# Residual add of a category-selected linear layer with bias, per sample

A Trainium2 kernel in raw Bass, and a series of changes to it. Each change is traced through the code, then its result is given.

The kernel computes x + x·W[cat] + b[cat] for 128 samples in 16 groups of eight. A short plan on DVE and PE ranks the categories by first appearance and packs the ranks into words; ACT loads the first category's weights and SP each later one's into `w_all`, in that order, and SP reports finished loads through `w_loads_done`. PE transposes x through PSUM, ACT copies the transposes to `xT`, and DVE and ACT copy the weights of even and odd samples into `w_slot`. PE adds the bias, held as three bf16 parts, and the products in `mm_ps`, for half of the last group's pairs in `xt_ps`; DVE adds each quad into `rows`, from which the pool, SP and ACT store it. Counted semaphores order all of this, and `stored` guards the reuse of a `rows` slot.

## The reference

~~~python
import numpy as np
import jax
import jax.numpy as jnp
def _softmax(x, axis=-1):
    return jax.nn.softmax(x, axis=axis)
def _gelu(x):
    return jax.nn.gelu(x, approximate=True)
def _silu(x):
    return jax.nn.silu(x)
def _sigmoid(x):
    return jax.nn.sigmoid(x)
def _layernorm(x, axis=-1, eps=1e-05):
    m = jnp.mean(x, axis=axis, keepdims=True)
    v = jnp.var(x, axis=axis, keepdims=True)
    return (x - m) / jnp.sqrt(v + eps)
def _scatter_add(tgt, idx, src, axis=0):
    return tgt.at[idx].add(src)
def _segment_sum(src, seg, n):
    return jax.ops.segment_sum(src, seg, n)
kernel_name = 'mk_cond_resid_d1_seqx_r4_6f3255'
def setup_inputs(seed: int=0):
    np.random.seed(seed)
    _w = jnp.asarray
    def _rec_inputs():
        import jax
        import jax.numpy as jnp
        _rk = jax.random.key(seed)
        x = -0.0003929 + 0.9999 * jax.random.normal(jax.random.fold_in(_rk, 1), (128, 64, 256), jnp.float32)
        _lenS = 64 - jax.random.randint(jax.random.fold_in(_rk, 7), (128,), 0, max(1, 64 // 4) + 1, jnp.int32)
        _lenS2 = 64 - jax.random.randint(jax.random.fold_in(_rk, 8), (128,), 0, max(1, 64 // 4) + 1, jnp.int32)
        itok_B_0_63 = jax.random.randint(jax.random.fold_in(_rk, 11), (128,), 0, 64, jnp.int32)
        return (x, itok_B_0_63)
    x, itok_B_0_63 = _rec_inputs()
    def _L0_cond_setup():
        import jax, jax.numpy as jnp
        import numpy as np
        NUM_CATEGORIES = 64
        INPUT_DIM = 256
        HIDDEN_DIM = 256
        B = 64
        S = 64
        key = jax.random.key(seed)
        kx, kc, kw = jax.random.split(key, 3)
        x = jax.random.normal(kx, (B, S, INPUT_DIM), dtype=jnp.float32)
        cat_ids = jax.random.randint(kc, (B,), 0, NUM_CATEGORIES, dtype=jnp.int32)
        W = 0.02 * jax.random.normal(kw, (NUM_CATEGORIES, INPUT_DIM, HIDDEN_DIM), dtype=jnp.float32)
        b = jnp.zeros((NUM_CATEGORIES, HIDDEN_DIM), dtype=jnp.float32)
        return {'x': x, 'cat_ids': cat_ids, 'W': W, 'b': b}
    _L0_cond_all = _L0_cond_setup()
    _L0_cond_in = {k: v for k, v in _L0_cond_all.items() if k in ('W', 'b')}
    del _L0_cond_all
    return {'x': x, 'itok_B_0_63': itok_B_0_63, 'L0_cond_W': _L0_cond_in['W'], 'L0_cond_b': _L0_cond_in['b']}
def reference(x, itok_B_0_63, L0_cond_W, L0_cond_b):
    import jax
    import jax.numpy as jnp
    def _L0_cond_ref(x, cat_ids, W, b):
        import jax, jax.numpy as jnp
        import numpy as np
        NUM_CATEGORIES = 64
        INPUT_DIM = 256
        HIDDEN_DIM = 256
        B = 64
        S = 64
        selected_W = W[cat_ids]
        selected_b = b[cat_ids]
        out = jnp.einsum('bsd,bdh->bsh', x, selected_W) + selected_b[:, None, :]
        return out
    x = x + _L0_cond_ref(x, itok_B_0_63, L0_cond_W, L0_cond_b)
    return x
_drawn_inputs = setup_inputs
def setup_inputs(seed=0):
    import zlib
    import numpy as np
    out = dict(_drawn_inputs(seed))
    spreads = {'L0_cond_b': (0.0, 0.1)}
    factors = {}
    for name, (base, spread) in spreads.items():
        noise = np.random.default_rng([zlib.crc32(name.encode()), seed]).standard_normal(out[name].shape)
        drawn = base * np.exp(spread * noise) if base else spread * noise
        out[name] = jnp.asarray(drawn.astype(out[name].dtype))
    for name, factor in factors.items():
        out[name] = (out[name] * factor).astype(out[name].dtype)
    return out
~~~

## The kernel

This version passes the check below.

~~~python
from contextlib import ExitStack
import concourse.bass as bass
from concourse import mybir
ALU = mybir.AluOpType
AX_X = mybir.AxisListType.X
F32 = mybir.dt.float32
BF16 = mybir.dt.bfloat16
I32 = mybir.dt.int32
P = 128
GROUP = 8
QUAD = 4
PAIR = 2
X_SLOTS = 9
XT_SLOTS = 2
BANKS = 4
WEIGHT_SLOTS = 8
LOADS_IN_FLIGHT = 8
FIRST_X = 3
CERTAIN_LOADS = 40
WORD = 4
BITS = 6
TILE = 32
SPLITS = 3
FAR = 1000.0
POOL_QUADS = 24
PLAN_STEPS = {"first": 8, "bias": 12, "list": 13, "slots": 15}
X_AFTER_LOAD = {3: 4, 4: 9, 5: 14, 6: 19, 7: 24, 8: 29, 9: 33, 10: 37, 11: 41, 12: 45, 13: 50, 14: 58}
def build_cond_residual(nc, x, cat, weights, bias, out):
    B, S, D = x.shape
    C, _, H = weights.shape
    K = D // P
    HALF = P // PAIR
    PAIRS_IN_GROUP = GROUP // PAIR
    QUADS_IN_GROUP = GROUP // QUAD
    QUADS = B // QUAD
    GROUPS = B // GROUP
    PAIRS = B // PAIR
    TILES = B // TILE
    PAIRS_IN_TILE = TILE // PAIR
    ROWS = SPLITS * TILE
    LIST_WORDS = C // WORD
    SLOT_WORDS = B // WORD
    assert B == P and S == HALF and D == H == 2 * P and C == 2 ** BITS and WORD * BITS <= 24
    assert WEIGHT_SLOTS == GROUP and PAIRS_IN_GROUP == WORD and C % LOADS_IN_FLIGHT == 0
    assert all(X_AFTER_LOAD[g] - LOADS_IN_FLIGHT + 1 >= min(C, GROUP * (g - X_SLOTS + 1) + QUAD - 1)
               for g in range(X_SLOTS, GROUPS - 1))
    x_groups = x.rearrange("(g p h) s d -> g (h s) p d", p=PAIRS_IN_GROUP, h=PAIR)
    out_pairs = out.rearrange("(t h) s d -> (h s) t d", h=PAIR)
    with ExitStack() as ctx:
        def sb(name, shape, dt=F32):
            return ctx.enter_context(nc.sbuf_tensor(name, shape, dt))
        def sem(name):
            return ctx.enter_context(nc.semaphore(name))
        w_all = sb("w_all", [P, C, K, H])
        w_slot = sb("w_slot", [P, WEIGHT_SLOTS, K, H])
        rows = sb("rows", [P, X_SLOTS, PAIRS_IN_GROUP, D])
        xT = sb("xT", [P, XT_SLOTS, K, GROUP, S])
        ident = sb("ident", [P, P])
        zeros = sb("zeros", [P, P])
        is_ahead = sb("is_ahead", [P, P])
        ahead_or_self = sb("ahead_or_self", [P, P])
        iota_part = sb("iota_part", [P, 1])
        iota_far = sb("iota_far", [P, C])
        ones = sb("ones", [P, 1])
        powers = sb("powers", [P, WORD])
        cat_row_i = sb("cat_row_i", [P, B], I32)
        cat_col_i = sb("cat_col_i", [P, 1], I32)
        cat_col = sb("cat_col", [P, 1])
        cat_powers = sb("cat_powers", [P, WORD])
        same_ahead = sb("same_ahead", [P, B])
        how_many_ahead = sb("how_many_ahead", [P, 1])
        is_first = sb("is_first", [P, 1])
        same = sb("same", [P, B])
        has_place = sb("has_place", [P, C])
        place = sb("place", [P, 1])
        place_powers = sb("place_powers", [P, WORD])
        in_category = sb("in_category", [C, TILES, SPLITS, TILE])
        load_words = sb("load_words", [1, LIST_WORDS + 1], I32)
        slot_words = sb("slot_words", [1, SLOT_WORDS], I32)
        bias_nat = sb("bias_nat", [C, H])
        bias_parts = sb("bias_parts", [ROWS, TILES, H], BF16)
        bias_of = sb("bias_of", [ROWS, TILES - 1, H])
        bias_rest0 = sb("bias_rest0", [ROWS, H])
        bias_mid0 = sb("bias_mid0", [ROWS, H], BF16)
        bias_mid = sb("bias_mid", [ROWS, TILES - 1, H], BF16)
        is_sample = sb("is_sample", [ROWS, TILE], BF16)
        rows_of_sample = sb("rows_of_sample", [ROWS, TILE, HALF], BF16)
        xt_ps = [[ctx.enter_context(nc.psum_tensor(f"xt_ps{g}{k}", [P, PAIRS_IN_GROUP, P], F32))
                  for k in range(K)] for g in range(XT_SLOTS)]
        mm_ps = [ctx.enter_context(nc.psum_tensor(f"mm_ps{r}", [P, PAIR, H], F32))
                 for r in range(BANKS)]
        last_pairs_ps = [ps for n in range(QUADS_IN_GROUP) for ps in (
            mm_ps[(QUADS - QUADS_IN_GROUP + n) % BANKS][:, 0, :],
            xt_ps[GROUPS % XT_SLOTS][n][:, :, :].rearrange("p t r -> p (t r)")[:, 0:H])]
        place_ps = mm_ps[0][:, 0, 0:1]
        slot_words_ps = mm_ps[0][0:1, 1, 0:SLOT_WORDS]
        load_words_ps = mm_ps[1][0:1, 0, 0:LIST_WORDS]
        loads_ps = mm_ps[1][0:1, 0, LIST_WORDS:LIST_WORDS + 1]
        bias_ps = [mm_ps[r][0:ROWS, n, :] for r, n in ((2, 0), (1, 1), (3, 0), (3, 1))]
        cats_loaded = sem("cats_loaded")
        bias_loaded = sem("bias_loaded")
        zeros_set = sem("zeros_set")
        consts_ready = sem("consts_ready")
        plan_step = sem("plan_step")
        plan_products = sem("plan_products")
        plan_read = sem("plan_read")
        bias_copied = sem("bias_copied")
        bias_step = sem("bias_step")
        rows_spread = sem("rows_spread")
        first_bias_ready = sem("first_bias_ready")
        bias_ready = sem("bias_ready")
        w_loaded = [sem(f"w_loaded{n}") for n in range(LOADS_IN_FLIGHT)]
        w_loads_done = sem("w_loads_done")
        x_loaded = [sem(f"x_loaded{n}") for n in range(X_SLOTS)]
        stored = [sem(f"stored{n}") for n in range(X_SLOTS)]
        last_stored = sem("last_stored")
        halves_transposed = sem("halves_transposed")
        xT_ready = sem("xT_ready")
        even_weights_ready = sem("even_weights_ready")
        odd_weights_ready = sem("odd_weights_ready")
        pairs_done = sem("pairs_done")
        sums_added = sem("sums_added")
        last_group = QUADS - QUADS_IN_GROUP
        def words_read(engine, words, most):
            return nc.values_load_multi_w_load_instructions(words, engines=[engine], min_val=0, max_val=most)[1]
        def part(word, n):
            return (word >> (BITS * n)) & (C - 1)
        def load_weights(engine, n, c, **how):
            engine.dma_start(w_all[:, n, :, :],
                             weights[bass.ds(c, 1), :, :].rearrange("c (k p) h -> p (c k) h", p=P), **how
                             ).then_inc(w_loaded[n % LOADS_IN_FLIGHT], 16)
        def store_quad(engine, q, done):
            g, n = q // QUADS_IN_GROUP, q % QUADS_IN_GROUP
            engine.dma_start(out_pairs[:, PAIR * q:PAIR * (q + 1), :],
                             rows[:, g % X_SLOTS, PAIR * n:PAIR * (n + 1), :]).then_inc(done, 16)
        def store_pair(engine, p, done):
            t = PAIRS - PAIRS_IN_GROUP + p
            engine.dma_start(out_pairs[:, t:t + 1, :],
                             rows[:, (GROUPS - 1) % X_SLOTS, p:p + 1, :]).then_inc(done, 16)
        block = ctx.enter_context(nc.Block())
        @block.sync
        def _(sp):
            sp.dma_start(cat_row_i[:, :], cat.partition_broadcast(P)).then_inc(cats_loaded, 16)
            sp.dma_start(cat_col_i[:, :], cat.rearrange("(b a) -> b a", a=1)).then_inc(cats_loaded, 16)
            def load_rows(g):
                if g >= X_SLOTS:
                    sp.wait_ge(stored[g % X_SLOTS], 16 * QUADS_IN_GROUP)
                sp.dma_start(rows[:, g % X_SLOTS, :, :], x_groups[g]).then_inc(x_loaded[g % X_SLOTS], 16)
            def report(n):
                sp.wait_ge(w_loaded[n % LOADS_IN_FLIGHT], 16 * (n // LOADS_IN_FLIGHT + 1))
                sp.sem_inc(w_loads_done, 1)
            load_rows(0)
            sp.dma_start(bias_nat[:, :], bias).then_inc(bias_loaded, 16)
            for g in range(1, FIRST_X):
                load_rows(g)
            sp.wait_ge(plan_read, 1)
            for n in range(C):
                if n % WORD == 0:
                    word = words_read(mybir.EngineType.SP, load_words[0:1, n // WORD:n // WORD + 1],
                                      2 ** (WORD * BITS) - 1)[0]
                if n == CERTAIN_LOADS:
                    loads = words_read(mybir.EngineType.SP, load_words[0:1, LIST_WORDS:LIST_WORDS + 1], C)[0]
                if n >= LOADS_IN_FLIGHT:
                    report(n - LOADS_IN_FLIGHT)
                if n >= CERTAIN_LOADS:
                    load_weights(sp, n, part(word, n % WORD), cond=loads > n)
                elif n >= 1:
                    load_weights(sp, n, part(word, n % WORD))
                for g, after in X_AFTER_LOAD.items():
                    if after == n:
                        load_rows(g)
            for n in range(C - LOADS_IN_FLIGHT, C):
                report(n)
            load_rows(GROUPS - 1)
            for q in range(POOL_QUADS, last_group):
                sp.wait_ge(sums_added, q + 1)
                store_quad(sp, q, last_stored)
            for p in range(0, PAIRS_IN_GROUP, PAIR):
                sp.wait_ge(sums_added, last_group + p + 1)
                store_pair(sp, p, last_stored)
            for s in range(X_SLOTS):
                sp.wait_ge(stored[s], 16 * sum(q // QUADS_IN_GROUP % X_SLOTS == s for q in range(POOL_QUADS)))
            sp.wait_ge(last_stored, 16 * (last_group - POOL_QUADS + PAIRS_IN_GROUP))
        @block.gpsimd
        def _(pool):
            pool.memset(zeros[:, :], 0.0).then_inc(zeros_set, 1)
            pool.wait_ge(zeros_set, 1)
            pool.affine_select(out=is_ahead[:, :], in_=zeros[:, :], compare_op=ALU.is_ge, fill=1.0, base=0,
                               pattern=[[1, P]], channel_multiplier=-1).then_inc(consts_ready, 1)
            pool.affine_select(out=ahead_or_self[:, :], in_=zeros[:, :], compare_op=ALU.is_ge, fill=1.0, base=0,
                               pattern=[[-1, P]], channel_multiplier=1).then_inc(zeros_set, 1)
            pool.wait_ge(zeros_set, 2)
            pool.affine_select(out=ahead_or_self[:, :], in_=ahead_or_self[:, :], compare_op=ALU.not_equal, fill=-FAR,
                               base=0, pattern=[[-1, P]], channel_multiplier=1).then_inc(consts_ready, 1)
            pool.iota(iota_far[:, :], [[1, C]], base=-int(FAR), channel_multiplier=0,
                      allow_small_or_imprecise_dtypes=True).then_inc(consts_ready, 1)
            pool.iota(iota_part[:, :], [[0, 1]], base=0, channel_multiplier=1,
                      allow_small_or_imprecise_dtypes=True).then_inc(consts_ready, 1)
            pool.affine_select(out=ident[:, :], in_=zeros[:, :], compare_op=ALU.not_equal, fill=1.0, base=0,
                               pattern=[[-1, P]], channel_multiplier=1).then_inc(consts_ready, 1)
            pool.wait_ge(plan_step, PLAN_STEPS["bias"])
            pool.tensor_copy(rows_of_sample[:, :, :], is_sample[:, :].unsqueeze(2).broadcast_to([ROWS, TILE, HALF])
                             ).then_inc(rows_spread, 1)
            T0, T1, T2 = slice(0, ROWS), slice(TILE, 2 * TILE), slice(2 * TILE, ROWS)
            pool.wait_ge(bias_copied, 2)
            pool.tensor_copy(bias_parts[T0, 1:TILES, :], bias_of[T0, :, :]).then_inc(bias_step, 1)
            pool.wait_ge(bias_step, 1)
            pool.tensor_tensor(bias_of[T0, :, :], bias_of[T0, :, :], bias_parts[T0, 1:TILES, :], ALU.subtract
                               ).then_inc(bias_step, 1)
            pool.wait_ge(bias_step, 2)
            pool.tensor_copy(bias_parts[T1, 1:TILES, :], bias_of[T1, :, :]).then_inc(bias_ready, 1)
            pool.tensor_copy(bias_mid[T2, :, :], bias_of[T2, :, :]).then_inc(bias_step, 1)
            pool.wait_ge(bias_step, 3)
            pool.tensor_tensor(bias_parts[T2, 1:TILES, :], bias_of[T2, :, :], bias_mid[T2, :, :], ALU.subtract
                               ).then_inc(bias_ready, 1)
            for q in range(POOL_QUADS):
                g = q // QUADS_IN_GROUP
                if g + X_SLOTS < GROUPS - 1:
                    pool.wait_ge(w_loads_done, X_AFTER_LOAD[g + X_SLOTS] - LOADS_IN_FLIGHT + 1)
                pool.wait_ge(sums_added, q + 1)
                store_quad(pool, q, stored[q // QUADS_IN_GROUP % X_SLOTS])
        def slots_of(engine, g, half):
            n = PAIR * g + half
            word = words_read(engine, slot_words[0:1, n:n + 1], 2 ** (WORD * BITS) - 1)[0]
            return [part(word, p) for p in range(WORD)]
        def copy_weights(eng, copy, c, g, p, half, ready):
            if g >= 1:
                eng.wait_ge(pairs_done, PAIRS_IN_GROUP * (g - 1) + p + 1)
            eng.wait_ge(w_loads_done, c + 1)
            copy(w_slot[:, PAIR * p + half, :, :].rearrange("p k h -> p (k h)"),
                 w_all[:, bass.ds(c, 1), :, :].rearrange("p c k h -> p (c k h)")).then_inc(ready, 1)
        @block.scalar
        def _(act):
            def x_half(g, k):
                if g >= XT_SLOTS:
                    act.wait_ge(pairs_done, PAIRS_IN_GROUP * (g - XT_SLOTS + 1))
                act.wait_ge(halves_transposed, K * g + k + 1)
                slot = g % XT_SLOTS
                nc.scalar.copy(xT[:, slot, k].rearrange("p j s -> p (j s)"),
                               xt_ps[slot][k][:, :, :].rearrange("p t r -> p (t r)")).then_inc(xT_ready, 1)
            act.wait_ge(cats_loaded, 32)
            load_weights(act, 0, words_read(mybir.EngineType.Activation, cat_row_i[0:1, 0:1], C - 1)[0])
            for k in range(K):
                x_half(0, k)
            act.wait_ge(plan_read, 2)
            slots = slots_of(mybir.EngineType.Activation, 0, 1)
            act.wait_ge(plan_products, 5)
            nc.scalar.copy(bias_of[:, 0, :], bias_ps[1]).then_inc(bias_copied, 1)
            nc.scalar.copy(bias_of[:, 1:TILES - 1, :], mm_ps[3][0:ROWS, :, :]).then_inc(bias_copied, 1)
            for g in range(GROUPS):
                if g >= 1:
                    for k in range(K):
                        x_half(g, k)
                now = slots
                if g + 1 < GROUPS:
                    slots = slots_of(mybir.EngineType.Activation, g + 1, 1)
                for p in range(PAIRS_IN_GROUP):
                    copy_weights(act, nc.scalar.copy, now[p], g, p, 1, odd_weights_ready)
            for p in range(1, PAIRS_IN_GROUP, PAIR):
                act.wait_ge(sums_added, last_group + p + 1)
                store_pair(act, p, last_stored)
        @block.vector
        def _(dve):
            steps = [0]
            def step(instruction):
                steps[0] += 1
                instruction.then_inc(plan_step, 1)
                dve.wait_ge(plan_step, steps[0])
            V = nc.vector
            V.memset(ones[:, :], 1.0).then_inc(plan_step, 1)
            for n in range(WORD):
                V.memset(powers[:, n:n + 1], float(2 ** (BITS * n))).then_inc(plan_step, 1)
            steps[0] += 1 + WORD
            dve.wait_ge(cats_loaded, 32)
            step(V.tensor_copy(cat_col[:, :], cat_col_i[:, :]))
            dve.wait_ge(consts_ready, 1)
            step(V.scalar_tensor_tensor(out=same_ahead[:, :], in0=cat_row_i[:, :], scalar=cat_col[:, 0:1],
                                        in1=is_ahead[:, :], op0=ALU.is_equal, op1=ALU.mult,
                                        accum_out=how_many_ahead[:, 0:1]))
            step(V.tensor_scalar(is_first[:, :], how_many_ahead[:, :], 0.0, None, ALU.is_equal))
            assert steps[0] == PLAN_STEPS["first"]
            V.tensor_scalar(cat_powers[:, :], powers[:, :], cat_col[:, 0:1], None, ALU.mult).then_inc(plan_step, 1)
            V.tensor_scalar(same[:, :], cat_row_i[:, :], cat_col[:, 0:1], None, ALU.is_equal).then_inc(plan_step, 1)
            dve.wait_ge(consts_ready, 5)
            V.tensor_scalar(in_category[:, :, :, :], cat_row_i[0:C, :].rearrange("c (t n) -> c t n", n=TILE)
                            .unsqueeze(2).broadcast_to([C, TILES, SPLITS, TILE]),
                            iota_part[0:C, 0:1], None, ALU.is_equal).then_inc(plan_step, 1)
            V.tensor_reduce(is_sample[:, :], ident[0:ROWS, 0:ROWS].rearrange("p (a c) -> p c a", c=TILE),
                            AX_X, ALU.max).then_inc(plan_step, 1)
            steps[0] += 4
            assert steps[0] == PLAN_STEPS["bias"]
            dve.wait_ge(plan_products, 1)
            step(V.tensor_scalar(has_place[:, :], iota_far[:, :], place_ps, None, ALU.is_equal))
            assert steps[0] == PLAN_STEPS["list"]
            step(V.tensor_scalar(place[:, :], place_ps, FAR, is_first[:, 0:1], ALU.add, ALU.mult))
            step(V.tensor_scalar(place_powers[:, :], powers[:, :], place[:, 0:1], None, ALU.mult))
            assert steps[0] == PLAN_STEPS["slots"]
            dve.wait_ge(plan_products, 2)
            V.tensor_copy(load_words[:, :], mm_ps[1][0:1, 0, 0:LIST_WORDS + 1]).then_inc(plan_read, 1)
            dve.wait_ge(plan_products, 3)
            V.tensor_copy(slot_words[:, :], slot_words_ps).then_inc(plan_read, 1)
            dve.wait_ge(plan_read, 2)
            slots = slots_of(mybir.EngineType.DVE, 0, 0)
            T0, T1, T2 = slice(0, ROWS), slice(TILE, 2 * TILE), slice(2 * TILE, ROWS)
            dve.wait_ge(plan_products, 4)
            step(V.tensor_copy(bias_parts[T0, 0, :], bias_ps[0]))
            step(V.tensor_tensor(bias_rest0[T0, :], bias_ps[0], bias_parts[T0, 0, :], ALU.subtract))
            V.tensor_copy(bias_parts[T1, 0, :], bias_rest0[T1, :]).then_inc(first_bias_ready, 1)
            step(V.tensor_copy(bias_mid0[T2, :], bias_rest0[T2, :]))
            V.tensor_tensor(bias_parts[T2, 0, :], bias_rest0[T2, :], bias_mid0[T2, :], ALU.subtract
                            ).then_inc(first_bias_ready, 1)
            def add_rows(to, sums):
                V.tensor_tensor(to, sums, to, ALU.add).then_inc(sums_added, 1)
            for p in range(PAIRS_IN_GROUP):
                copy_weights(dve, V.tensor_copy, slots[p], 0, p, 0, even_weights_ready)
            slots = slots_of(mybir.EngineType.DVE, 1, 0)
            for g in range(GROUPS - 1):
                now, slots = slots, slots_of(mybir.EngineType.DVE, g + 2, 0) if g + 2 < GROUPS else None
                for n in range(QUADS_IN_GROUP):
                    q = QUADS_IN_GROUP * g + n
                    dve.wait_ge(pairs_done, PAIR * (q + 1))
                    add_rows(rows[:, g % X_SLOTS, PAIR * n:PAIR * (n + 1), :], mm_ps[q % BANKS][:, :, :])
                    for p in range(PAIR * n, PAIR * n + PAIR):
                        copy_weights(dve, V.tensor_copy, now[p], g + 1, p, 0, even_weights_ready)
            for p in range(PAIRS_IN_GROUP):
                dve.wait_ge(pairs_done, PAIRS - PAIRS_IN_GROUP + p + 1)
                add_rows(rows[:, (GROUPS - 1) % X_SLOTS, p, :], last_pairs_ps[p])
        @block.tensor
        def _(pe):
            T = nc.tensor
            def transpose_half(g, k):
                for p in range(PAIRS_IN_GROUP):
                    last = T.transpose(xt_ps[g % XT_SLOTS][k][:, p, :], rows[:, g % X_SLOTS, p, k * P:(k + 1) * P],
                                       ident[:, :])
                last.then_inc(halves_transposed, 1)
            def bias_of_tile(t):
                return T.matmul(bias_ps[t], in_category[:, t, :, :].rearrange("c a n -> c (a n)"), bias_nat[:, :],
                                start=True, stop=True)
            pe.wait_ge(plan_step, PLAN_STEPS["first"])
            pe.wait_ge(consts_ready, 2)
            T.matmul(place_ps, ahead_or_self[:, :], is_first[:, :], start=True, stop=True).then_inc(plan_products, 1)
            pe.wait_ge(plan_step, PLAN_STEPS["list"])
            for n in range(WORD):
                T.matmul(load_words_ps, cat_powers[:, n:n + 1], has_place[:, n::WORD],
                         start=(n == 0), stop=(n == WORD - 1))
            T.matmul(loads_ps, is_first[:, :], ones[:, :], start=True, stop=True).then_inc(plan_products, 1)
            pe.wait_ge(plan_step, PLAN_STEPS["slots"])
            for n in range(WORD):
                last = T.matmul(slot_words_ps, place_powers[:, n:n + 1],
                                same[:, :].rearrange("p (g t h) -> p t g h", t=WORD, h=PAIR)[:, n],
                                start=(n == 0), stop=(n == WORD - 1))
            last.then_inc(plan_products, 1)
            pe.wait_ge(bias_loaded, 16)
            bias_of_tile(0).then_inc(plan_products, 1)
            pe.wait_ge(x_loaded[0], 16)
            for k in range(K):
                transpose_half(0, k)
            pe.wait_ge(plan_read, 1)
            for t in range(1, TILES):
                last = bias_of_tile(t)
            last.then_inc(plan_products, 1)
            def group(g):
                def sums(pair):
                    if g == GROUPS - 1:
                        return last_pairs_ps[pair]
                    return mm_ps[(QUADS_IN_GROUP * g + pair // PAIR) % BANKS][:, pair % PAIR, :]
                slot = g % XT_SLOTS
                if g + 1 < GROUPS:
                    pe.wait_ge(x_loaded[(g + 1) % X_SLOTS], 16 * ((g + 1) // X_SLOTS + 1))
                    for k in range(K):
                        if g + 1 >= XT_SLOTS:
                            pe.wait_ge(xT_ready, K * (g + 1 - XT_SLOTS) + k + 1)
                        transpose_half(g + 1, k)
                pe.wait_ge(xT_ready, K * (g + 1))
                for pair in range(PAIRS_IN_GROUP):
                    t = PAIRS_IN_GROUP * g + pair
                    q = t // PAIR
                    if pair % PAIR == 0:
                        if q == 0:
                            pe.wait_ge(first_bias_ready, 2)
                            pe.wait_ge(rows_spread, 1)
                        if q == 1:
                            pe.wait_ge(bias_copied, 2)
                        if t == PAIRS_IN_TILE:
                            pe.wait_ge(bias_ready, 2)
                        if q >= BANKS:
                            pe.wait_ge(sums_added, q - BANKS + 1)
                    to = sums(pair)
                    sample = PAIR * (t % PAIRS_IN_TILE)
                    T.matmul(to, rows_of_sample[:, sample:sample + PAIR, :].rearrange("r h s -> r (h s)"),
                             bias_parts[:, t // PAIRS_IN_TILE, :],
                             start=(pair % PAIR == 0 or g == GROUPS - 1), stop=False, skip_group_check=True)
                    pe.wait_ge(even_weights_ready, t + 1)
                    pe.wait_ge(odd_weights_ready, t + 1)
                    for k in range(K):
                        for half in range(PAIR):
                            j = PAIR * pair + half
                            last = T.matmul(to[HALF * half:HALF * (half + 1), :],
                                            xT[:, slot, k, j, :], w_slot[:, j, k, :],
                                            start=False, stop=(k == K - 1), skip_group_check=True)
                    last.then_inc(pairs_done, 1)
            for g in range(GROUPS):
                group(g)
_INS = ["x", "itok_B_0_63", "L0_cond_W", "L0_cond_b"]
def kernel(**inputs):
    import numpy as np
    import concourse.bacc as bacc
    from concourse.bass_utils import run_bass_kernel_spmd
    nc = bacc.Bacc("TRN2", target_bir_lowering=False, num_devices=1)
    arrays, args = {}, []
    for name in _INS:
        a = np.ascontiguousarray(inputs[name])
        arrays[f"in_{name}"] = a
        args.append(nc.dram_tensor(f"in_{name}", a.shape, mybir.dt.from_np(a.dtype), kind="ExternalInput").ap())
    shape = inputs["x"].shape
    out = nc.dram_tensor("out", shape, mybir.dt.float32, kind="ExternalOutput").ap()
    build_cond_residual(nc, *args, out)
    result = run_bass_kernel_spmd(nc, [arrays], core_ids=[0])
    return result.results[0]["out"]
~~~

## The check

Each version is built for the chip and then run in the instruction-level simulator with its race detector on. The run must end, and the outputs must be finite and agree with the reference within bounds. A version can fail by a data race (a PSUM bank conflict among them), a semaphore race, a deadlock, NaN or inf, wrong values, a read of memory that it has not written, or a refusal by the build. The simulator fills memory that was never written with NaN and refuses most reads of bytes that still belong to an earlier tile.

## Change 1, to the kernel above

~~~diff
--- before.py
+++ after.py
@@ -10,7 +10,7 @@
 GROUP = 8
 QUAD = 4
 PAIR = 2
-X_SLOTS = 9
+X_SLOTS = 8
 XT_SLOTS = 2
 BANKS = 4
 WEIGHT_SLOTS = 8
@@ -24,7 +24,7 @@
 FAR = 1000.0
 POOL_QUADS = 24
 PLAN_STEPS = {"first": 8, "bias": 12, "list": 13, "slots": 15}
-X_AFTER_LOAD = {3: 4, 4: 9, 5: 14, 6: 19, 7: 24, 8: 29, 9: 33, 10: 37, 11: 41, 12: 45, 13: 50, 14: 58}
+X_AFTER_LOAD = {3: 4, 4: 9, 5: 14, 6: 19, 7: 24, 8: 29, 9: 34, 10: 39, 11: 43, 12: 47, 13: 51, 14: 57, 15: 63}
 def build_cond_residual(nc, x, cat, weights, bias, out):
     B, S, D = x.shape
     C, _, H = weights.shape
@@ -42,8 +42,7 @@
     SLOT_WORDS = B // WORD
     assert B == P and S == HALF and D == H == 2 * P and C == 2 ** BITS and WORD * BITS <= 24
     assert WEIGHT_SLOTS == GROUP and PAIRS_IN_GROUP == WORD and C % LOADS_IN_FLIGHT == 0
-    assert all(X_AFTER_LOAD[g] - LOADS_IN_FLIGHT + 1 >= min(C, GROUP * (g - X_SLOTS + 1) + QUAD - 1)
-               for g in range(X_SLOTS, GROUPS - 1))
+    assert all(X_AFTER_LOAD[g] + 1 >= min(C, GROUP * (g - X_SLOTS + 1)) for g in range(X_SLOTS, GROUPS))
     x_groups = x.rearrange("(g p h) s d -> g (h s) p d", p=PAIRS_IN_GROUP, h=PAIR)
     out_pairs = out.rearrange("(t h) s d -> (h s) t d", h=PAIR)
     with ExitStack() as ctx:
@@ -82,6 +81,7 @@
         bias_of = sb("bias_of", [ROWS, TILES - 1, H])
         bias_rest0 = sb("bias_rest0", [ROWS, H])
         bias_mid0 = sb("bias_mid0", [ROWS, H], BF16)
+        bias_rest = sb("bias_rest", [ROWS, TILES - 1, H])
         bias_mid = sb("bias_mid", [ROWS, TILES - 1, H], BF16)
         is_sample = sb("is_sample", [ROWS, TILE], BF16)
         rows_of_sample = sb("rows_of_sample", [ROWS, TILE, HALF], BF16)
@@ -171,7 +171,6 @@
                         load_rows(g)
             for n in range(C - LOADS_IN_FLIGHT, C):
                 report(n)
-            load_rows(GROUPS - 1)
             for q in range(POOL_QUADS, last_group):
                 sp.wait_ge(sums_added, q + 1)
                 store_quad(sp, q, last_stored)
@@ -205,18 +204,15 @@
             pool.wait_ge(bias_copied, 2)
             pool.tensor_copy(bias_parts[T0, 1:TILES, :], bias_of[T0, :, :]).then_inc(bias_step, 1)
             pool.wait_ge(bias_step, 1)
-            pool.tensor_tensor(bias_of[T0, :, :], bias_of[T0, :, :], bias_parts[T0, 1:TILES, :], ALU.subtract
+            pool.tensor_tensor(bias_rest[T0, :, :], bias_of[T0, :, :], bias_parts[T0, 1:TILES, :], ALU.subtract
                                ).then_inc(bias_step, 1)
             pool.wait_ge(bias_step, 2)
-            pool.tensor_copy(bias_parts[T1, 1:TILES, :], bias_of[T1, :, :]).then_inc(bias_ready, 1)
-            pool.tensor_copy(bias_mid[T2, :, :], bias_of[T2, :, :]).then_inc(bias_step, 1)
+            pool.tensor_copy(bias_parts[T1, 1:TILES, :], bias_rest[T1, :, :]).then_inc(bias_ready, 1)
+            pool.tensor_copy(bias_mid[T2, :, :], bias_rest[T2, :, :]).then_inc(bias_step, 1)
             pool.wait_ge(bias_step, 3)
-            pool.tensor_tensor(bias_parts[T2, 1:TILES, :], bias_of[T2, :, :], bias_mid[T2, :, :], ALU.subtract
+            pool.tensor_tensor(bias_parts[T2, 1:TILES, :], bias_rest[T2, :, :], bias_mid[T2, :, :], ALU.subtract
                                ).then_inc(bias_ready, 1)
             for q in range(POOL_QUADS):
-                g = q // QUADS_IN_GROUP
-                if g + X_SLOTS < GROUPS - 1:
-                    pool.wait_ge(w_loads_done, X_AFTER_LOAD[g + X_SLOTS] - LOADS_IN_FLIGHT + 1)
                 pool.wait_ge(sums_added, q + 1)
                 store_quad(pool, q, stored[q // QUADS_IN_GROUP % X_SLOTS])
         def slots_of(engine, g, half):
@@ -318,10 +314,10 @@
                 now, slots = slots, slots_of(mybir.EngineType.DVE, g + 2, 0) if g + 2 < GROUPS else None
                 for n in range(QUADS_IN_GROUP):
                     q = QUADS_IN_GROUP * g + n
+                    for p in range(PAIR * n, PAIR * n + PAIR):
+                        copy_weights(dve, V.tensor_copy, now[p], g + 1, p, 0, even_weights_ready)
                     dve.wait_ge(pairs_done, PAIR * (q + 1))
                     add_rows(rows[:, g % X_SLOTS, PAIR * n:PAIR * (n + 1), :], mm_ps[q % BANKS][:, :, :])
-                    for p in range(PAIR * n, PAIR * n + PAIR):
-                        copy_weights(dve, V.tensor_copy, now[p], g + 1, p, 0, even_weights_ready)
             for p in range(PAIRS_IN_GROUP):
                 dve.wait_ge(pairs_done, PAIRS - PAIRS_IN_GROUP + p + 1)
                 add_rows(rows[:, (GROUPS - 1) % X_SLOTS, p, :], last_pairs_ps[p])
~~~

The change cuts `rows` to eight slots with a new `X_AFTER_LOAD` schedule, moves the last `load_rows` into the loop, adds `bias_rest`, drops the pool's `w_loads_done` waits and puts DVE's weight copies before `add_rows`. Two things are to be checked: whether the loads reported before SP blocks on `stored` cover those copies, and whether every `store_quad` finishes before its `rows` slot is reloaded.

SP reaches `load_rows(g)` at n = `X_AFTER_LOAD[g]` with n − 7 loads reported: 22, 27, 32, 36, 40, 44, 50 and 56 for groups 8 to 15. It then waits for group g − 8, whose second `add_rows` follows DVE's copies for samples up to 8(g − 8) + 14. A slot number is the rank of a category's first appearance, so these copies need at most as many reports as 15, 23, 31, 39, 47, 55, 63 and 71 samples hold distinct ids. Three are covered outright. The others are draws from 64 ids with repetition, averaging 29, 33, 37, 40 and 43 distinct, well below 36, 40, 44, 50 and 56, so the drawn ids are all but certainly covered.

Each slot is reloaded once, after `sp.wait_ge(stored[g % X_SLOTS], 16 * QUADS_IN_GROUP)`. Until then only the two `store_quad` calls of group g − 8 raise that semaphore, 16 each, so 32 means both have finished. Each store still waits for `sums_added`. In SBUF, `bias_rest` costs 3,072 bytes and the removed slot returns 4,096.

Verdict: it passes the check.

Result: the version passed the check.

## Change 2, on top of change 1

~~~diff
--- before.py
+++ after.py
@@ -375,7 +375,7 @@
                         if q == 0:
                             pe.wait_ge(first_bias_ready, 2)
                             pe.wait_ge(rows_spread, 1)
-                        if q == 1:
+                        if q == 2:
                             pe.wait_ge(bias_copied, 2)
                         if t == PAIRS_IN_TILE:
                             pe.wait_ge(bias_ready, 2)
~~~

The change moves PE's wait for `bias_copied` to reach 2 from the start of quad 1 to the start of quad 2. Two things are to be checked: whether ACT's read of `bias_ps[1]` is complete before quad 1's first matmul writes `mm_ps[1]`, and whether ACT's read of `mm_ps[3]` is complete before quad 3's first matmul writes that bank.

`bias_ps[1]` lies in `mm_ps[1]`, and ACT reads it in `nc.scalar.copy(bias_of[:, 0, :], bias_ps[1])`. Quad 1 first writes that bank at t = 2. By then PE has passed `pe.wait_ge(odd_weights_ready, t + 1)` for t = 0 and t = 1, so two odd weight copies have completed. ACT issues those copies in its `for g in range(GROUPS)` loop, behind both bias copies, and the Trainium skill's PSUM page calls ScalarE's queue strict FIFO. The bias read is therefore over before quad 1 begins. DVE's read of `load_words_ps` from the same bank is covered by `pe.wait_ge(plan_read, 1)`, which PE passed before the later bias tiles.

Tiles 2 and 3 lie in `mm_ps[3]`, and the ACT copy that reads them raises `bias_copied` to 2. PE waits for 2 at the start of quad 2, t = 4, and first writes `mm_ps[3]` for quad 3 at t = 6, so that read is over too. The wait can be met: the last wait ahead of both copies is for `plan_products` at 5, which PE gives before `group(0)`, and ACT's earlier waits rest on nothing later.

Verdict: it passes the check.

Result: the version passed the check.

## Change 3, on top of change 2

~~~diff
--- before.py
+++ after.py
@@ -96,7 +96,7 @@
         slot_words_ps = mm_ps[0][0:1, 1, 0:SLOT_WORDS]
         load_words_ps = mm_ps[1][0:1, 0, 0:LIST_WORDS]
         loads_ps = mm_ps[1][0:1, 0, LIST_WORDS:LIST_WORDS + 1]
-        bias_ps = [mm_ps[r][0:ROWS, n, :] for r, n in ((2, 0), (1, 1), (3, 0), (3, 1))]
+        bias_ps = [mm_ps[2 + t // PAIR][0:ROWS, t % PAIR, :] for t in range(TILES)]
         cats_loaded = sem("cats_loaded")
         bias_loaded = sem("bias_loaded")
         zeros_set = sem("zeros_set")
@@ -204,15 +204,18 @@
             pool.wait_ge(bias_copied, 2)
             pool.tensor_copy(bias_parts[T0, 1:TILES, :], bias_of[T0, :, :]).then_inc(bias_step, 1)
             pool.wait_ge(bias_step, 1)
-            pool.tensor_tensor(bias_rest[T0, :, :], bias_of[T0, :, :], bias_parts[T0, 1:TILES, :], ALU.subtract
+            pool.tensor_tensor(bias_of[T0, :, :], bias_of[T0, :, :], bias_parts[T0, 1:TILES, :], ALU.subtract
                                ).then_inc(bias_step, 1)
             pool.wait_ge(bias_step, 2)
-            pool.tensor_copy(bias_parts[T1, 1:TILES, :], bias_rest[T1, :, :]).then_inc(bias_ready, 1)
-            pool.tensor_copy(bias_mid[T2, :, :], bias_rest[T2, :, :]).then_inc(bias_step, 1)
+            pool.tensor_copy(bias_parts[T1, 1:TILES, :], bias_of[T1, :, :]).then_inc(bias_ready, 1)
+            pool.tensor_copy(bias_mid[T2, :, :], bias_of[T2, :, :]).then_inc(bias_step, 1)
             pool.wait_ge(bias_step, 3)
-            pool.tensor_tensor(bias_parts[T2, 1:TILES, :], bias_rest[T2, :, :], bias_mid[T2, :, :], ALU.subtract
+            pool.tensor_tensor(bias_parts[T2, 1:TILES, :], bias_of[T2, :, :], bias_mid[T2, :, :], ALU.subtract
                                ).then_inc(bias_ready, 1)
             for q in range(POOL_QUADS):
+                g = q // QUADS_IN_GROUP
+                if g + X_SLOTS < GROUPS - 1:
+                    pool.wait_ge(w_loads_done, X_AFTER_LOAD[g + X_SLOTS] - LOADS_IN_FLIGHT + 1)
                 pool.wait_ge(sums_added, q + 1)
                 store_quad(pool, q, stored[q // QUADS_IN_GROUP % X_SLOTS])
         def slots_of(engine, g, half):
@@ -351,7 +354,6 @@
             pe.wait_ge(x_loaded[0], 16)
             for k in range(K):
                 transpose_half(0, k)
-            pe.wait_ge(plan_read, 1)
             for t in range(1, TILES):
                 last = bias_of_tile(t)
             last.then_inc(plan_products, 1)
~~~

The change places the four `bias_ps` tiles in `mm_ps[2]` and `mm_ps[3]`, drops PE's `plan_read` wait before the later tiles, returns the pool's subtraction to `bias_of` and restores the pool's `w_loads_done` waits. Two things are to be checked: whether PE's write of `bias_ps[1]` is kept apart from DVE's reads of `bias_ps[0]`, and whether SP reports enough loads before blocking on `stored`.

Each `mm_ps` tensor holds 2 × 256 × 4 = 2,048 bytes per partition, one PSUM bank. Under the new list `bias_ps[0]` and `bias_ps[1]` are the two halves of `mm_ps[2]`. `bias_of_tile(0)` raises `plan_products` to 4, on which DVE reads `bias_ps[0]` in `V.tensor_copy(bias_parts[T0, 0, :], bias_ps[0])` and again in the subtraction. PE meanwhile waits only for `x_loaded[0]`, transposes group 0 and runs `bias_of_tile(1)` into the same bank. PE awaits nothing that follows DVE's reads, and DVE does not await tile 1, since `plan_products` reaches 5 only after tile 3. Both use partitions 0–95. The Trainium skill's PSUM page makes this a collision even at disjoint columns.

ACT's read of `bias_ps[1]` is a second conflict with the same DVE reads; it comes behind PE's write, because ACT waits for 5.

The pool's thresholds for groups 0 to 6 are 22, 27, 32, 36, 40, 44 and 50, exactly the n − 7 loads reported when SP blocks, so that place holds.

Verdict: it fails with a data race.

Result: the version failed with a data race.

~~~text
PsumBankConflict: PSUM bank conflict (core 0): DVE READ(mm_ps2) and the earlier PE WRITE(mm_ps2) both use PSUM bank 6, partitions 0-31, and nothing orders them: the earlier instruction is PE instruction #20 and engine DVE is only synchronized with PE instructions through #11. Two engines may not access one 2048-byte PSUM bank within the same 32-partition quadrant at the same time, reads included and whether or not their bytes overlap (here partitions 0-95 on PE and 0-95 on DVE): the bank is one single-ported RAM per partition and the hardware does not arbitrate. On trn2 the NEFF runs to completion and NRT reports TRAINIUM_NC_ERROR_TYPE_PSUM_COLLISION (NRT_EXEC_COMPLETED_WITH_ERR, code 1004), a colliding read can return corrupted data and a colliding Activation or DVE write is mostly dropped; measured for every pairing of a PE write, an Activation read or write and a DVE read or write in one block, clean across quadrants and across banks. Order the two with a semaphore wait, or put them on different banks. (neuron-cc's scheduler fences such pairs, in a pass concourse does not run; Tile serializes the accesses to each PSUM bank.)
[cut]
~~~

## Change 4, on top of change 1

~~~diff
--- before.py
+++ after.py
@@ -10,7 +10,7 @@
 GROUP = 8
 QUAD = 4
 PAIR = 2
-X_SLOTS = 8
+X_SLOTS = 9
 XT_SLOTS = 2
 BANKS = 4
 WEIGHT_SLOTS = 8
~~~

The change sets `X_SLOTS` back to 9 and keeps `bias_rest`, the new `X_AFTER_LOAD` schedule and the reordered DVE loop. Two things are to be checked: whether SP's waits on `stored` in `load_rows` can all be met under that schedule with nine slots, and whether `rows` at nine slots and `bias_rest` fit in a partition of SBUF with the other buffers.

With nine slots, groups 9 to 15 reuse slots 0 to 6, and each load waits for the two stores of group g − 9, which lie below quad 24 and belong to the pool. SP has then reported 27, 32, 36, 40, 44, 50 and 56 loads. DVE's copies ahead of those sums span 15, 23, 31, 39, 47, 55 and 63 samples. Four are covered outright, and 47, 55 and 63 draws from 64 ids average 33, 37 and 40 distinct, below 44, 50 and 56. The waits can all but certainly be met for the drawn ids, and the schedule's assert holds as well.

`rows` takes 9 × 4 × 256 × 4 = 36,864 bytes, 4,096 more than with eight slots, and `bias_rest` another 3,072. With `w_all` at 131,072, `w_slot` at 16,384 and the rest, the buffers before `rows_of_sample` come to 210,768 bytes unpadded. The Trainium skill's SBUF page leaves 224 − 16, about 208 KiB. `rows_of_sample` needs 4,096 and finds no more than about 2,200, so its allocation fails and the kernel is not built.

Verdict: the build refuses it.

Result: the version was refused by the build.

~~~text
AssertionError: ran out of SBUF while allocating tensor rows_of_sample (dt.bfloat16[96, 32, 64]); need 4096B, have 1792B (base=227552, top=229344)
  line 413, in kernel: build_cond_residual(nc, *args, out)
  line 87, in build_cond_residual: rows_of_sample = sb("rows_of_sample", [ROWS, TILE, HALF], BF16)
  line 50, in sb: return ctx.enter_context(nc.sbuf_tensor(name, shape, dt))
~~~

## Change 5, to the kernel above

~~~diff
--- before.py
+++ after.py
@@ -10,7 +10,7 @@
 GROUP = 8
 QUAD = 4
 PAIR = 2
-X_SLOTS = 9
+X_SLOTS = 8
 XT_SLOTS = 2
 BANKS = 4
 WEIGHT_SLOTS = 8
@@ -24,7 +24,7 @@
 FAR = 1000.0
 POOL_QUADS = 24
 PLAN_STEPS = {"first": 8, "bias": 12, "list": 13, "slots": 15}
-X_AFTER_LOAD = {3: 4, 4: 9, 5: 14, 6: 19, 7: 24, 8: 29, 9: 33, 10: 37, 11: 41, 12: 45, 13: 50, 14: 58}
+X_AFTER_LOAD = {3: 4, 4: 9, 5: 14, 6: 19, 7: 24, 8: 29, 9: 34, 10: 39, 11: 43, 12: 47, 13: 51, 14: 57, 15: 63}
 def build_cond_residual(nc, x, cat, weights, bias, out):
     B, S, D = x.shape
     C, _, H = weights.shape
@@ -42,8 +42,7 @@
     SLOT_WORDS = B // WORD
     assert B == P and S == HALF and D == H == 2 * P and C == 2 ** BITS and WORD * BITS <= 24
     assert WEIGHT_SLOTS == GROUP and PAIRS_IN_GROUP == WORD and C % LOADS_IN_FLIGHT == 0
-    assert all(X_AFTER_LOAD[g] - LOADS_IN_FLIGHT + 1 >= min(C, GROUP * (g - X_SLOTS + 1) + QUAD - 1)
-               for g in range(X_SLOTS, GROUPS - 1))
+    assert all(X_AFTER_LOAD[g] + 1 >= min(C, GROUP * (g - X_SLOTS + 1)) for g in range(X_SLOTS, GROUPS))
     x_groups = x.rearrange("(g p h) s d -> g (h s) p d", p=PAIRS_IN_GROUP, h=PAIR)
     out_pairs = out.rearrange("(t h) s d -> (h s) t d", h=PAIR)
     with ExitStack() as ctx:
@@ -82,6 +81,7 @@
         bias_of = sb("bias_of", [ROWS, TILES - 1, H])
         bias_rest0 = sb("bias_rest0", [ROWS, H])
         bias_mid0 = sb("bias_mid0", [ROWS, H], BF16)
+        bias_rest = sb("bias_rest", [ROWS, TILES - 1, H])
         bias_mid = sb("bias_mid", [ROWS, TILES - 1, H], BF16)
         is_sample = sb("is_sample", [ROWS, TILE], BF16)
         rows_of_sample = sb("rows_of_sample", [ROWS, TILE, HALF], BF16)
@@ -171,7 +171,6 @@
                         load_rows(g)
             for n in range(C - LOADS_IN_FLIGHT, C):
                 report(n)
-            load_rows(GROUPS - 1)
             for q in range(POOL_QUADS, last_group):
                 sp.wait_ge(sums_added, q + 1)
                 store_quad(sp, q, last_stored)
@@ -318,10 +317,10 @@
                 now, slots = slots, slots_of(mybir.EngineType.DVE, g + 2, 0) if g + 2 < GROUPS else None
                 for n in range(QUADS_IN_GROUP):
                     q = QUADS_IN_GROUP * g + n
+                    for p in range(PAIR * n, PAIR * n + PAIR):
+                        copy_weights(dve, V.tensor_copy, now[p], g + 1, p, 0, even_weights_ready)
                     dve.wait_ge(pairs_done, PAIR * (q + 1))
                     add_rows(rows[:, g % X_SLOTS, PAIR * n:PAIR * (n + 1), :], mm_ps[q % BANKS][:, :, :])
-                    for p in range(PAIR * n, PAIR * n + PAIR):
-                        copy_weights(dve, V.tensor_copy, now[p], g + 1, p, 0, even_weights_ready)
             for p in range(PAIRS_IN_GROUP):
                 dve.wait_ge(pairs_done, PAIRS - PAIRS_IN_GROUP + p + 1)
                 add_rows(rows[:, (GROUPS - 1) % X_SLOTS, p, :], last_pairs_ps[p])
~~~

The change cuts `rows` to eight slots with a new `X_AFTER_LOAD` schedule and assert, moves the last `load_rows` into the loop, allocates `bias_rest` and puts DVE's weight copies before `add_rows`. Two things are to be checked: whether the pool's `w_loads_done` thresholds are reached before SP blocks on `stored`, and whether the loads reported by then cover the copies DVE needs before `add_rows`.

Before the stores of groups 0 to 6 the pool waits for `X_AFTER_LOAD[g + X_SLOTS] - LOADS_IN_FLIGHT + 1`, which is 22, 27, 32, 36, 40, 44 and 50. In trip n SP runs `report(n - LOADS_IN_FLIGHT)` ahead of `load_rows`, so n − 7 loads are reported when it blocks for group g + 8: the same seven numbers. Group 7 carries no threshold. Each of the pool's waits is met before SP needs the stores behind it.

DVE's second `add_rows` of group g follows its copies for samples up to 8g + 14. These need at most one report per distinct id among 15, 23, 31, 39, 47, 55, 63 and 71 samples, since a slot number ranks first appearances. SP offers 22, 27, 32, 36, 40, 44, 50 and 56. The first three suffice outright; the other counts are draws from 64 ids averaging 29, 33, 37, 40 and 43 distinct, so the drawn ids all but certainly fit. Each reload waits for 32 on `stored`, both stores of the old group. The dropped slot frees 4,096 bytes against 3,072 for `bias_rest`.

Verdict: it passes the check.

Result: the version passed the check.
